# Masked attention, then a shared and top-two routed expert feed-forward

A Trainium2 kernel in raw Bass, and a series of changes to it. Each change is traced through the code, then its result is given.

The kernel runs in three blocks in which every engine has its own instruction stream and semaphores order the streams. The first block handles two attention units per batch: queries are split into high and low parts, stacked by DMA into `q_stack` and `k_stack`, multiplied on the tensor engine into PSUM banks, reduced on the vector engine and exponentiated on the scalar engine. Two shared PSUM banks serve the projections, transposes and router in the order of the `MISC` lists, guarded by `written` and `emptied`. The second block computes the shared expert and builds a slot table that groups token rows by expert into `NT` tiles of 128 rows. The third block gathers each tile, runs its expert, stores the result in `expert_rows`, adds the partner row of each token and scatters to `out`.

## The inputs

The reference program's inputs, by name, type and shape:

~~~text
x: float32 [16, 256, 512]
cond_2048: float32 [16, 512]
L0_cond_Wq: float32 [256, 256]
L0_cond_Wo: float32 [256, 256]
L0_ffn_router_w: float32 [512, 8]
L0_ffn_gate_up_w: float32 [8, 512, 512]
L0_ffn_down_w: float32 [8, 256, 512]
L0_ffn_shared_gate_w: float32 [512, 256]
L0_ffn_shared_up_w: float32 [512, 256]
L0_ffn_shared_down_w: float32 [256, 512]
~~~

## The kernel

This version passes the check below. Parts that the changes do not touch are left out, as marked.

~~~python
from contextlib import ExitStack
import numpy as np
import concourse.bass as bass
from concourse import mybir
ALU = mybir.AluOpType
ACT = mybir.ActivationFunctionType
AX = mybir.AxisListType
F32 = mybir.dt.float32
F32R = mybir.dt.float32r
I32 = mybir.dt.int32
P = 128
BANK = 512
DK = 32
NEG = -1e30
LOWEST = -3.0e38
FIRST, MIDDLE, PENULT, LAST = range(4)
MISC = [("v1", (2, 3), 0), ("proj1", (4, 7), 1), ("prev_sums1", (9,), 0), ("prev_hid0", (10, 14), 1),
        ("max1", (11,), 0),
        ("prev_hid1", (16, 18), 0), ("v0", (19,), 1), ("proj0", (20, 22), 1), ("prev_hidT0", (23,), 0),
        ("sums0", (25,), 0), ("prev_hidT1", (26,), 1), ("max0", (27,), 0), ("prev_router", (28, 30, 31), 0)]
MASKED_AT = {"proj1": 8, "proj0": 23}
EMPTIED_AT = {"proj1": 8, "proj0": 24}
MISC_SETUP = [("wqT", 0), ("p0", 1), ("p1", 0), ("first_v0", 1), ("woT", 0), ("p2", 1), ("first_max0", 0)]
MISC_TAIL = [("tail_sums1", 0), ("tail_hid0", 1), ("tail_hid1", 0), ("tail_hidT0", 0), ("tail_hidT1", 1),
             ("tail_router", 0)]
BANK_OF = dict([(m[0], m[-1]) for m in MISC + MISC_SETUP + MISC_TAIL])
def misc_list(kind):
    return [m for m in MISC
            if not (kind == FIRST and m[0].startswith("prev"))
            and not (kind == PENULT and m[0] == "proj0")
            and not (kind == LAST and m[0] in ("proj0", "proj1", "v0", "max0"))]
def in_bank(uses, name):
    return [m[0] for m in uses if m[-1] == BANK_OF[name]]
def misc_count(b, kind, name):
# ... lines 35 to 41 left out
def setup_count(name):
    return in_bank(MISC_SETUP, name).index(name)
# ... lines 44 to 47 left out
def build(nc, x, cond, wq, wo, router_w, gate_up_w, down_w, sh_gate_w, sh_up_w, sh_down_w, out):
    B, D, T = x.shape
    E, _, F2 = gate_up_w.shape
    I = F2 // 2
    KD = D // P
    KT = T // P
    NQ = T // P
    G = D // P
    TOKENS = B * D
    TT = TOKENS // P
    SCALE = float(DK) ** -0.5
    assert T == BANK and KD == G == 2
    ctx = ExitStack()
    with ctx:
        def sb(name, shape, dt=F32):
            return ctx.enter_context(nc.sbuf_tensor(name, shape, dt))
        def sem(name):
            return ctx.enter_context(nc.semaphore(name))
        bank = [ctx.enter_context(nc.psum_tensor(f"bank{i}", [P, BANK], F32)) for i in range(8)]
        rows_ext = nc.dram_tensor("rows_ext_dram", [TOKENS, 2, T], F32)
        NT = (2 * TOKENS + E * (P - 1)) // P
        CLEARED = -(-NT // 8) * 8 * P
        expert_rows = nc.dram_tensor("expert_rows_dram", [CLEARED, T], F32)
        hidT_dram = nc.dram_tensor("hidT_dram", [B, P, KT, D], F32)
        ident = sb("ident", [P, P])
        logits_all = sb("logits_all", [P, TT, E])
        KI = I // P
        shared_in_hi, shared_in_lo = ([sb(f"shared_in_{part}{i}", [P, KT, I], F32R) for i in range(2)]
                                      for part in ("hi", "lo"))
        shared_out_hi, shared_out_lo = (sb(f"shared_out_{part}", [P, KI, T], F32R) for part in ("hi", "lo"))
        shared_hi, shared_lo = shared_in_hi + [shared_out_hi], shared_in_lo + [shared_out_lo]
        attention = ExitStack()
        ctx.enter_context(attention)
        def sb(name, shape, dt=F32):
            return attention.enter_context(nc.sbuf_tensor(name, shape, dt))
        HPU = 4
        NJ = HPU * NQ
        LEAD = 5
        UNITS = 2 * B
        MASK_NEG = 2.0 ** 102
        R_MASK, R_MAX = 3 * DK, 3 * DK + 1
        K_LOGIT, K_ALL = 3 * DK, R_MAX + 2
        STACK_LOADS, MASK_LOADS, MAX_LOADS, SPLIT_STORES = 16 * 6, 16 * 2, 16 * 2, 16 * 2
        ADDS = 6
# ... lines 92 to 100 left out
        mask_dram = nc.dram_tensor("mask_dram", [2, B, T], F32)
        hi_dram, lo_dram = (nc.dram_tensor(f"{part}_dram", [G, HPU, DK, T], F32) for part in ("hi", "lo"))
# ... lines 103 to 162 left out
        block = attention.enter_context(nc.Block())
        def rows(eng, body):
            body(0, FIRST, 0)
            with eng.Fori(0, (B - 4) // 2) as n:
# ... lines 167 to 171 left out
        def is_int(n, m):
            return isinstance(n, int) and n == m
# ... lines 174 to 178 left out
        def nth(b, par, each):
            return (b - par) // 2 * each + each if isinstance(b, int) else each // 2 * b + (each - each // 2 * par)
        def tail(name):
            return tail_count(B, name)
        def four(m):
            return m[:, :].rearrange("p (k c) -> p k c", c=P)
        def fill_stacks(eng, par, g):
            hi, lo = (part[g, :, :, :].rearrange("h d t -> d h t") for part in (hi_dram, lo_dram))
            for stack, parts in ((k_stack[par][g], (hi, hi, lo)), (q_stack[par][g], (hi, lo, hi))):
                for r, part in enumerate(parts):
                    eng.dma_start(stack[r * DK:(r + 1) * DK, :, :].bitcast(F32), part)\
                        .then_inc(stack_loaded[par][g], 16)
        @block.sync
        def _(sp):
            def passed():
                sp.sem_inc(sp_waits_passed, 1)
            def load_x(b, par):
                if not (isinstance(b, int) and b < 2):
                    sp.wait_ge(qm_ready, 2 * b - 2)
                    passed()
                sp.dma_start(x_row[par][:, :, :], x[bass.ds(b, 1)].rearrange("o (k p) t -> p (o k) t", p=P))\
                    .then_inc(x_loaded[par], 16)
                sp.dma_start(mask_wide[par][:, :], cond[bass.ds(b, 1), :].broadcast_to([P, T]))\
                    .then_inc(wide_loaded[par], 16)
            def clear_rows(b):
                n = CLEARED // B
                r = -(-n // P) + 1
                while n % r:
                    r = r + 1
                dst = expert_rows[bass.ds(b * n, n), :].rearrange("(p r) t -> p r t", r=r)
                sp.dma_start(dst, zero_rows[0:n // r, :].unsqueeze(1).broadcast_to([n // r, r, T]))\
                    .then_inc(rows_cleared, 16)
            def load_heads(g):
                sp.wait_ge(lo_ready, 1)
                for h in range(HPU):
                    for stack, parts in ((k_stack[0][g], (q_hi[g], q_hi[g], q_lo[g])),
                                         (q_stack[0][g], (q_hi[g], q_lo[g], q_hi[g]))):
                        for r, part in enumerate(parts):
                            sp.dma_start(stack[r * DK:(r + 1) * DK, h, :].bitcast(F32),
                                         part[h * DK:(h + 1) * DK, :].bitcast(F32)).then_inc(head_loaded[h], 16)
            def store_split(b, par, g, part):
                u = 2 * b + g
                if part == 0 and not (isinstance(u, int) and u < 2):
                    b2, par2, _ = place(b, par, g, -2)
                    sp.wait_ge(stack_loaded[par2][g], nth(b2, par2, STACK_LOADS))
                    passed()
                ready, src, dst = ((hi_ready, q_hi, hi_dram), (lo_ready, q_lo, lo_dram))[part]
                sp.wait_ge(ready, u + 1)
                passed()
                sp.dma_start(dst[g, :, :, :].rearrange("h d t -> (h d) t"), src[g][:, :].bitcast(F32))\
                    .then_inc(split_stored, 16)
            def load_stacks(b, par, g):
# ... lines 231 to 263 left out
            sp.sem_inc(split_stored, SPLIT_STORES)
            sp.sem_inc(stack_loaded[0][0], STACK_LOADS)
            sp.dma_start(w_nat[:, 0, :, :], wq.rearrange("(m p) d -> p m d", p=P)).then_inc(weights_loaded[0], 16)
            load_x(0, 0)
            sp.dma_start(mask_rows[:, :], cond).then_inc(mask_loaded, 16)
            load_x(1, 1)
            sp.dma_start(w_nat[:, 1, :, :], wo.rearrange("(m p) d -> p m d", p=P)).then_inc(weights_loaded[1], 16)
            sp.dma_start(router_sb[:, :, :], router_w.rearrange("(k p) e -> p k e", p=P)).then_inc(router_loaded, 16)
            sp.wait_ge(zeros_ready, 1)
            sp.wait_ge(mask_split, 1)
            for i, part in enumerate((mask_rows, mask_k)):
                sp.dma_start(mask_dram[i, :, :], part[:, :]).then_inc(mask_stored, 16)
            load_heads(0)
            sp.wait_ge(ones_ready, 5)
            sp.wait_ge(mask_stored, 32)
            load_mask_row(0, 0, 0)
            load_mask_row(0, 0, 1)
            store_split(1, 1, 0, 0)
            store_split(1, 1, 0, 1)
            load_max(0, 0, "first_max0", setup_count("first_max0"))
            def body(b, kind, par):
                for g in range(G):
                    if g == 0 and exists(kind, 1, 3):
                        load_x(b + 2, par)
                    if g == 0 and kind == LAST:
# ... lines 289 to 313 left out
        @block.gpsimd
        def _(pool):
            def passed():
                pool.sem_inc(pool_waits_passed, 1)
            nc.gpsimd.memset(ident[:, :], 0.0).then_inc(ident_cleared, 1)
            pool.wait_ge(ident_cleared, 1)
            nc.gpsimd.affine_select(out=ident[:, :], in_=ident[:, :], compare_op=ALU.not_equal, fill=1.0,
                                    base=0, pattern=[[-1, P]], channel_multiplier=1).then_inc(ident_ready, 1)
            pool.wait_ge(mask_loaded, 16)
            nc.gpsimd.tensor_scalar(mask_k[:, :], mask_rows[:, :], MASK_NEG, -MASK_NEG, ALU.mult, ALU.add)\
                .then_inc(mask_split, 1)
            def lower(b, g):
                u = 2 * b + g
                pool.wait_ge(hi_ready, u + 1)
                passed()
                if is_int(u, 2):
                    for loaded in head_loaded:
                        pool.wait_ge(loaded, STACK_LOADS)
                elif not (isinstance(u, int) and u < 2):
                    pool.wait_ge(split_stored, SPLIT_STORES * (u - 1))
                    passed()
                nc.gpsimd.tensor_tensor(q_lo[g][:, :], qm[:, :], q_hi[g][:, :].bitcast(F32), ALU.subtract)\
                    .then_inc(lo_ready, 1)
            def add_probs(b, g, k, pair):
                u = 2 * b + g
                pool.wait_ge(probs_ready, NJ * u + HPU * k + 2 * pair + 2)
                passed()
                total = key_sum[g][:, 2 * pair:2 * pair + 2, :]
                def probs(k):
                    return probsT[:, HPU * k + 2 * pair:HPU * k + 2 * pair + 2, :]
                if k == 1:
                    if not (isinstance(u, int) and u < 2):
                        pool.wait_ge(normalised, u - 1)
                        passed()
                    nc.gpsimd.tensor_tensor(total, probs(0), probs(1), ALU.add).then_inc(added, 1)
                else:
                    pool.wait_ge(added, ADDS * u + 2 * (k - 2) + pair + 1)
                    passed()
                    nc.gpsimd.tensor_tensor(total, total, probs(k), ALU.add).then_inc(added, 1)
# ... lines 353 to 363 left out
            for n, (hi, lo, raw) in enumerate(zip(shared_hi, shared_lo, shared_raw)):
                pool.wait_ge(shared_hi_ready, n + 1)
                nc.gpsimd.tensor_tensor(lo[:, :, :], raw, hi[:, :, :].bitcast(F32), ALU.subtract)
        @block.tensor
        def _(pe):
            def turn(dst, src, n=P):
                return nc.tensor.transpose(dst, src, ident[0:n, 0:n])
            def turn_blocks(dst, src, ks):
                for k in ks:
                    last = turn(dst[:, k * P:(k + 1) * P], src(k))
                return last
            def share(n, part, parts):
                return range(part * n // parts, (part + 1) * n // parts)
            def turn_weights(m, part, parts, i):
                pe.wait_ge(weights_loaded[i], 16)
                for k in range(KD):
# ... lines 380 to 382 left out
                return last
            def project_q(m, part, parts, b, par, g):
                if part == 0:
                    pe.wait_ge(x_loaded[par], nth(b, par, 16))
# ... lines 387 to 389 left out
                return last
            def turn_values(m, part, parts, b, g):
                if part == 0:
                    pe.wait_ge(hi_ready, 2 * b + g + 1)
                return turn_blocks(m, lambda k: qt[g][:, k * P:(k + 1) * P], share(NQ, part, parts))
            def turn_max(m, part, parts, b, g):
                pe.wait_ge(logits_reduced, NJ * (2 * b + g + 1))
                return turn(m[0:NJ, 0:P], row_max[g][:, :])
            def add_up(m, part, parts, b, g):
                pe.wait_ge(added, ADDS * (2 * b + g + 1))
                for h in range(HPU):
                    last = nc.tensor.matmul(m[h * DK:(h + 1) * DK, :], ones_col[:, :], key_sum[g][:, h, :],
                                            start=True, stop=True)
                return last
            def hidden_half(m, part, parts, b, e):
                for g in share(G, part, parts):
                    pe.wait_ge(normalised, 2 * b + g + 1)
                    last = nc.tensor.matmul(m[:, :], woT[:, g, e * P:(e + 1) * P], ctxn[:, g, :],
                                            start=(g == 0), stop=(g == G - 1))
                return last
            def turn_hidden(m, part, parts, e, copied):
                if part == 0:
                    pe.wait_ge(emptied[BANK_OF[f"prev_hid{e}"]], copied)
                return turn_blocks(m, lambda k: hid[:, e, k * P:(k + 1) * P], share(KT, part, parts))
            def route(m, part, parts, copied):
                for n in share(KD * KT, part, parts):
                    e, k = divmod(n, KT)
# ... lines 417 to 420 left out
                return last
            def use_part(name, count, part, parts, f, *args):
                i = BANK_OF[name]
                if part == 0 and not is_int(count, 0):
# ... lines 425 to 448 left out
            def find_logits(b, par, g, i):
                n = NJ * (2 * b + g) + i
                h, q = divmod(i, NQ)
                if isinstance(n, int) and n < NJ:
                    if q == 0:
                        pe.wait_ge(head_loaded[h], STACK_LOADS)
                elif i == 0:
                    pe.wait_ge(stack_loaded[par][g], nth(b, par, STACK_LOADS))
                if not (isinstance(n, int) and n < 2):
                    pe.wait_ge(logits_reduced, n - 1)
                nc.tensor.matmul(logit_bank[i % 2][:, :], q_stack[par][g][0:K_LOGIT, h, q * P:(q + 1) * P],
                                 k_stack[par][g][0:K_LOGIT, h, :], start=True, stop=True).then_inc(logits_written, 1)
            def find_keys(b, par, g, j):
                n = NJ * (2 * b + g) + j
# ... lines 463 to 468 left out
                nc.tensor.matmul(key_bank[j % 2][:, :], k_stack[par][g][0:K_ALL, h, k * P:(k + 1) * P],
                                 q_stack[par][g][0:K_ALL, h, :], start=True, stop=True).then_inc(keys_written, 1)
            def weigh(b, g, k):
                u = 2 * b + g
                pe.wait_ge(probs_ready, NJ * u + HPU * (k + 1))
                if k == 0 and not (isinstance(u, int) and u < 2):
                    pe.wait_ge(normalised, u - 1)
# ... lines 476 to 489 left out
            use("first_max0", setup_count("first_max0"), turn_max, 0, 0)
            pe.wait_ge(ones_ready, 5)
            for i in range(LEAD):
                find_logits(0, 0, 1, i)
# ... lines 494 to 518 left out
        def _(act):
# ... lines 520 to 523 left out
            def upper(b, g, name, count):
# ... lines 525 to 530 left out
                elif not (isinstance(u, int) and u < 2):
                    act.wait_ge(split_stored, SPLIT_STORES * (u - 1))
                nc.scalar.activation(q_hi[g][:, :], qm[:, :], ACT.Copy).then_inc(hi_ready, 1)
            def upper_max(b, par, g, name, count):
                i = BANK_OF[name]
# ... lines 536 to 555 left out
            def empty_misc(b, kind, par, slot):
                for name, s, _ in misc_list(kind):
# ... lines 558 to 568 left out
                    elif name == "max1":
                        upper_max(b, par, 1, name, c)
                    elif name == "max0":
                        upper_max(b + 1, 1 - par, 0, name, c)
                    elif name.startswith("prev_hidT"):
# ... lines 574 to 576 left out
                        act.wait_ge(hidden_stored, 16 * b)
                        empty(name, c, hid[:, int(name[-1]), :])
            def weights(name, dst):
                empty(name, setup_count(name), dst, lambda m: m[:, :].rearrange("p (k c) -> p k c", k=KD))
            weights("wqT", wqT[:, :, :])
            upper(0, 0, "p0", setup_count("p0"))
            upper(0, 1, "p1", setup_count("p1"))
            empty_values(0, 0, "first_v0", setup_count("first_v0"))
            weights("woT", woT[:, :, :])
            for ready, src, dst in ((hi_ready, q_hi[1], hi_dram), (lo_ready, q_lo[1], lo_dram)):
                act.wait_ge(ready, 2)
                act.dma_start(dst[1, :, :, :].rearrange("h d t -> (h d) t"), src[:, :].bitcast(F32)).then_inc(split_stored, 16)
            act.wait_ge(split_stored, 2 * SPLIT_STORES)
            fill_stacks(act, 0, 1)
            upper(1, 0, "p2", setup_count("p2"))
            upper_max(0, 0, 0, "first_max0", setup_count("first_max0"))
            def body(b, kind, par):
                for s in range(2 * NJ):
                    g, j = divmod(s, NJ)
                    exp(b, g, j)
                    empty_misc(b, kind, par, s)
                    if kind == LAST and g == 1 and j in (4, 8, 12):
                        act.wait_ge(shared_loaded, 48)
                        hi, raw = shared_hi[j // 4 - 1], shared_raw[j // 4 - 1]
                        nc.scalar.activation(hi[:, :, :], raw, ACT.Copy).then_inc(shared_hi_ready, 1)
# ... lines 602 to 609 left out
        def _(dve):
# ... lines 611 to 621 left out
            def mask_q(b, par, g, name, count):
                u = 2 * b + g
                i = BANK_OF[name]
                dve.wait_ge(wide_loaded[par], nth(b, par, 16))
                if not is_int(u, 0):
                    dve.wait_ge(lo_ready, u)
                dve.wait_ge(written[i], count + 1)
                nc.vector.tensor_tensor(qm[:, :], misc[i][:, :], mask_wide[par][:, :], ALU.mult).then_inc(qm_ready, 1)
            def turn_sums(name, count):
                i = BANK_OF[name]
# ... lines 632 to 634 left out
            def invert(name, count, u):
                dve.wait_ge(emptied[BANK_OF[name]], count + 1)
                nc.vector.reciprocal(inv_sum[:, :], sums_turned[:, :, 0]).then_inc(inv_chain, 1)
                dve.wait_ge(inv_chain, 2 * u + 1)
                nc.vector.transpose(inv_wide[:, :], inv_sum[:, :].unsqueeze(2).broadcast_to([P, T // DK, DK]))\
                    .then_inc(inv_chain, 1)
            def normalise(b, g):
                u = 2 * b + g
                dve.wait_ge(inv_chain, 2 * u + 2)
                dve.wait_ge(weighed, NQ * (u + 1))
                nc.vector.tensor_tensor(ctxn[:, g, :], ctx_bank[g][:, :], inv_wide[:, :], ALU.mult).then_inc(normalised, 1)
            def do_misc(b, kind, par, slot):
                g, j = divmod(slot, NJ)
# ... lines 648 to 661 left out
                    lower_max(b1, g1, maxi, misc_count(b, kind, maxi))
                if j == 12 and sums in names:
                    if g == 1 and kind != FIRST:
                        dve.wait_ge(written[BANK_OF["prev_hid1"]], misc_count(b, kind, "prev_hid1") + 1)
                    normalise(bs, gs)
                if slot == 31 and kind != FIRST:
                    i, c = BANK_OF["prev_router"], misc_count(b, kind, "prev_router")
                    dve.wait_ge(written[i], c + 1)
                    nc.vector.tensor_copy(logits_all[:, bass.ds((b - 1) * KD, KD), :],
                                          misc[i][:, 0:KD * E].rearrange("p (k e) -> p k e", k=KD)).then_inc(emptied[i], 1)
            nc.vector.memset(ones_col[:, :], 1.0).then_inc(ones_ready, 1)
            nc.vector.memset(zero_rows[:, :], 0.0).then_inc(zeros_ready, 1)
            for stacks in k_stack:
                for stack in stacks:
                    nc.vector.memset(stack[R_MASK:P, :, :].bitcast(F32), 1.0).then_inc(ones_ready, 1)
            mask_q(0, 0, 0, "p0", setup_count("p0"))
            mask_q(0, 0, 1, "p1", setup_count("p1"))
            mask_q(1, 1, 0, "p2", setup_count("p2"))
            for i in range(NJ):
                reduce(0, 0, i)
            lower_max(0, 0, "first_max0", setup_count("first_max0"))
            for i in range(LEAD):
                reduce(0, 1, i)
            def body(b, kind, par):
                for s in range(2 * NJ):
                    g, j = divmod(s, NJ)
                    du, i = divmod(j + LEAD, NJ)
                    if exists(kind, g, du + 1):
                        bb, _, gg = place(b, par, g, du + 1)
                        reduce(bb, gg, i)
# ... lines 692 to 694 left out
            invert("tail_sums1", tail("tail_sums1"), UNITS - 1)
            dve.wait_ge(written[BANK_OF["prev_hid1"]], misc_count(B - 1, LAST, "prev_hid1") + 1)
            normalise(B - 1, 1)
            i = BANK_OF["tail_router"]
# ... lines 699 to 702 left out
        NOWHERE = 16384
        ROW, PROB, PARTNER, OUT = range(4)
        def sb(name, shape, dt=F32):
            return ctx.enter_context(nc.sbuf_tensor(name, shape, dt))
# ... lines 707 to 711 left out
        slot_table = nc.dram_tensor("slot_table_dram", [P * NT, 4], I32)
        shared = ExitStack()
        ctx.enter_context(shared)
        with shared:
            def rb(name, shape, dt=F32):
                return shared.enter_context(nc.sbuf_tensor(name, shape, dt))
            def fb(name, shape, dt=F32):
                return [rb(f"{name}{i}", shape, dt) for i in range(2)]
            def fsem(name):
                return shared.enter_context(nc.semaphore(name))
# ... lines 722 to 794 left out
            def _(sp):
                def load(b):
                    i = b % 3
                    if b >= 3:
                        sp.wait_ge(tok_lo_ready, 2 * (b - 2))
                    sp.dma_start(tok[i][:, :, :], hidT_dram[b, :, :, :])\
                        .then_inc(tok_loaded[i], 16)
                def load_x(b):
                    i = b % 2
                    if b >= 2:
                        sp.wait_ge(total_ready, 2 * (b - 1))
                    sp.dma_start(x_in[i][:, :, :], x[b].rearrange("(k p) t -> p k t", p=P)).then_inc(x_in_loaded[i], 16)
                def store(b):
                    i = b % 2
                    sp.wait_ge(total_ready, 2 * (b + 1))
                    sp.dma_start(rows_ext[b * D:(b + 1) * D, 1, :].rearrange("(k p) t -> p k t", p=P), total[i][:, :, :])\
                        .then_inc(total_stored[i], 16)
                load(0)
                load(1)
                load_x(0)
                load_x(1)
                sp.wait_ge(pads_ready, 3)
                sp.dma_start(slot_table.rearrange("(p n) c -> p n c", p=P), slot_info[:, :, :]).then_inc(pads_stored, 16)
                load(2)
                for b in range(B):
                    if b + 3 < B:
                        load(b + 3)
                    if b >= 1:
                        store(b - 1)
                        if b + 1 < B:
                            load_x(b + 1)
                sp.wait_ge(scattered, 16 * 2 * TT)
                sp.dma_start(slot_info[:, :, :], slot_table.rearrange("(p n) c -> p n c", p=P)).then_inc(info_loaded, 16)
                store(B - 1)
                for i in range(2):
                    sp.wait_ge(total_stored[i], 8 * B)
                sp.wait_ge(info_loaded, 16)
            @block2.gpsimd
            def _(pool):
                kw = dict(allow_small_or_imprecise_dtypes=True)
                nc.gpsimd.iota(expert_no[:, :, :], [[0, TT], [1, E]], base=0, channel_multiplier=0, **kw)
                nc.gpsimd.iota(tile_no[:, :], [[1, NT]], base=0, channel_multiplier=0, **kw)
                nc.gpsimd.iota(token_no[:, :], [[P, TT]], base=0, channel_multiplier=1, **kw)
                nc.gpsimd.memset(ones[:, :], 1.0).then_inc(constants_ready, 1)
                nc.gpsimd.memset(before_e[:, :, :], 1.0).then_inc(constants_ready, 1)
                pool.wait_ge(constants_ready, 2)
                nc.gpsimd.affine_select(out=earlier[:, :], in_=ones[:, :], compare_op=ALU.is_gt, fill=0.0,
                                        base=0, pattern=[[1, P]], channel_multiplier=-1)
                nc.gpsimd.affine_select(out=before_e[:, :, :], in_=before_e[:, :, :], compare_op=ALU.is_gt, fill=0.0,
                                        base=0, pattern=[[1, E], [-1, E]], channel_multiplier=0)\
                    .then_inc(constants_ready, 1)
                nc.gpsimd.iota(slot_info[:, :, ROW], [[0, NT]], base=0, channel_multiplier=0).then_inc(pads_ready, 1)
                nc.gpsimd.iota(slot_info[:, :, PROB], [[0, NT]], base=0, channel_multiplier=0).then_inc(pads_ready, 1)
                nc.gpsimd.iota(slot_info[:, :, PARTNER:], [[0, NT], [0, 2]], base=NOWHERE, channel_multiplier=0)\
                    .then_inc(pads_ready, 1)
                pool.wait_ge(pads_stored, 16)
                pool.wait_ge(info_ready, 1)
                for c in range(2):
                    for t in range(TT):
                        nc.gpsimd.indirect_dma_start(slot_table[:, :],
                                                     bass.IndirectOffsetOnAxis(ap=table_row[:, c, t:t + 1], axis=0),
                                                     info[:, c, t, :], None).then_inc(scattered, 16)
            @block2.tensor
            def _(pe):
                def products(dst, pairs, start=True, stop=True):
                    for n, (a, b) in enumerate(pairs):
                        last = nc.tensor.matmul(dst, a, b, start=(start and n == 0), stop=(stop and n == len(pairs) - 1))
                    return last
                def gate_up(b):
                    i = b % 2
                    if b >= 2:
                        pe.wait_ge(sh_done, b - 1)
                    for hi, lo, dst in zip(shared_in_hi, shared_in_lo, (gate_bank[i], up_bank[i])):
                        for m in range(KI):
                            cols = slice(m * P, (m + 1) * P)
                            for k in range(KT):
                                if m == 0 and k % 2 == 0:
                                    pe.wait_ge(tok_lo_ready, 2 * b + k // 2 + 1)
                                t_hi, t_lo = tok_hi[i][:, k, :], tok_lo[i][:, k, :]
                                last = products(dst[:, m * D:(m + 1) * D],
                                                ((hi[:, k, cols], t_hi), (hi[:, k, cols], t_lo), (lo[:, k, cols], t_hi)),
                                                k == 0, k == KT - 1)
                    last.then_inc(up_done, 1)
                def down(b):
                    i = b % 2
                    pe.wait_ge(sh_lo_ready, b + 1)
                    for h in range(KD):
                        if b >= 1:
                            pe.wait_ge(total_ready, 2 * b - 1 + h)
                        products(sum_bank[h][:, :],
                                 [(s[i][:, k, h * P:(h + 1) * P], w[:, k, :]) for k in range(KI)
                                  for s, w in ((sh_hi, shared_out_hi), (sh_hi, shared_out_lo), (sh_lo, shared_out_hi))])\
                            .then_inc(shared_done, 1)
                def count_rows():
                    pe.wait_ge(constants_ready, 3)
                    pe.wait_ge(both_ready, 1)
                    flat = both[:, :, :].rearrange("p t e -> p (t e)")
                    nc.tensor.matmul(count_bank[:, 0:TT * E], earlier[:, :], flat, start=True, stop=True)
                    nc.tensor.matmul(count_bank[:, TT * E:2 * TT * E], ones[:, :], flat, start=True, stop=True)\
                        .then_inc(counted, 1)
                for b in range(B):
                    gate_up(b)
                    if b == 1:
                        count_rows()
                    if b >= 1:
                        down(b - 1)
                down(B - 1)
            @block2.scalar
            def _(act):
                def upper_tokens(b):
                    act.wait_ge(tok_loaded[b % 3], 16 * (b // 3 + 1))
                    for h in range(2):
                        if h == 0 and b >= 2:
                            act.wait_ge(up_done, b - 1)
                        nc.scalar.activation(tok_hi[b % 2][:, 2 * h:2 * h + 2, :], tok[b % 3][:, 2 * h:2 * h + 2, :], ACT.Copy)\
                            .then_inc(tok_hi_ready, 1)
                def silu(b):
                    act.wait_ge(up_done, b + 1)
                    if b >= 1:
                        act.wait_ge(sh_done, b)
                    nc.scalar.activation(sgate[:, :, :], gate_bank[b % 2][:, :].rearrange("p (k c) -> p k c", k=KI),
                                         ACT.Silu).then_inc(sgate_done, 1)
                def upper_sh(b):
                    act.wait_ge(sh_done, b + 1)
                    if b >= 2:
                        act.wait_ge(shared_done, 2 * (b - 1))
                    nc.scalar.activation(sh_hi[b % 2][:, :, :], sh[:, :, :], ACT.Copy).then_inc(sh_hi_ready, 1)
                def load_expert(e):
                    act.dma_start(gate_up_sb[:, e * KT:(e + 1) * KT, :],
                                  gate_up_w[e].rearrange("(k p) f -> p k f", p=P)).then_inc(experts_loaded, 16)
                    act.dma_start(down_sb[:, e * KI:(e + 1) * KI, :],
                                  down_w[e].rearrange("(k p) d -> p k d", p=P)).then_inc(experts_loaded, 16)
                upper_tokens(0)
                upper_tokens(1)
                for b in range(B):
                    if b == 1:
                        act.wait_ge(best_ready, 1)
                        nc.scalar.activation(sigm[:, :, :], best[:, :, :], ACT.Exp, scale=-1.0).then_inc(sigm_ready, 1)
                    silu(b)
                    upper_sh(b)
                    if b + 2 < B:
                        upper_tokens(b + 2)
                    if 1 <= b <= E:
                        load_expert(b - 1)
# ... lines 939 to 1077 left out
        with experts:
            def eb(name, shape, dt=F32, n=2):
                return [experts.enter_context(nc.sbuf_tensor(f"{name}{i}", shape, dt)) for i in range(n)]
            def esem(name):
                return experts.enter_context(nc.semaphore(name))
            DEPTH = 6
            AHEAD = 3
# ... lines 1085 to 1102 left out
            h_done = esem("h_done")
            h_turned = esem("h_turned")
            h_copied = esem("h_copied")
            down_done = esem("down_done")
            out_ready = esem("out_ready")
            final_ready = esem("final_ready")
            stored = [esem(f"stored{i}") for i in range(2)]
            final_scattered = [esem(f"final_scattered{i}") for i in range(2)]
            block3 = experts.enter_context(nc.Block())
            def tiles(eng, step):
                for n in range(4):
                    step(n, n % 2)
                last = (NT - 2) // 2
                with eng.Fori(2, last) as n:
                    for i in range(2):
                        step(2 * n + i, i)
                for n in range(2 * last, NT + 3):
                    step(n, n % 2)
            def first(n, m=2):
                return isinstance(n, int) and n < m
            def exists(n):
                return not isinstance(n, int) or 0 <= n < NT
            out_rows = out.rearrange("b d t -> (b d) t")
            @block3.gpsimd
            def _(pool):
                def gather(n):
                    if n >= DEPTH:
                        pool.wait_ge(out_ready, n - DEPTH + 1)
                    nc.gpsimd.indirect_dma_start(rows_in[n % DEPTH][:, :, :].rearrange("p a t -> p (a t)"), None,
                                                 rows_ext.rearrange("r a t -> r (a t)"),
                                                 bass.IndirectOffsetOnAxis(ap=slot_info[:, n, ROW:ROW + 1], axis=0))\
                        .then_inc(gathered[n % DEPTH], 16)
                def gather_partners(n):
                    if n >= 1:
                        pool.wait_ge(stored[(n - 1) % 2], 16 * ((n - 1) // 2 + 1))
                    if n >= 2:
                        pool.wait_ge(final_ready, n - 1)
                    nc.gpsimd.indirect_dma_start(partner_rows[n % 2][:, :], None, expert_rows[:, :],
                                                 bass.IndirectOffsetOnAxis(ap=slot_info[:, n, PARTNER:PARTNER + 1], axis=0),
                                                 bounds_check=NT * P - 1, oob_is_err=False)\
                        .then_inc(partner_gathered[n % 2], 16)
                def scatter(n):
                    pool.wait_ge(final_ready, n + 1)
                    nc.gpsimd.indirect_dma_start(out_rows, bass.IndirectOffsetOnAxis(ap=slot_info[:, n, OUT:OUT + 1], axis=0),
                                                 rows_final[n % 2][:, :], None,
                                                 bounds_check=TOKENS - 1, oob_is_err=False)\
                        .then_inc(final_scattered[n % 2], 16)
                for n in range(AHEAD):
                    gather(n)
                for n in range(2):
                    nc.gpsimd.memset(partner_rows[n][:, :], 0.0).then_inc(partner_cleared, 1)
                pool.wait_ge(partner_cleared, 2)
                for n in range(NT + 2):
                    if n + AHEAD < NT:
                        gather(n + AHEAD)
                    if 0 <= n - 1 < NT:
                        gather_partners(n - 1)
                    if 0 <= n - 2:
                        scatter(n - 2)
                for i in range(2):
                    pool.wait_ge(final_scattered[i], 16 * ((NT + 1 - i) // 2))
            @block3.vector
            def _(dve):
                def scale_rows(n):
                    dve.wait_ge(gathered[n % DEPTH], 16 * (n // DEPTH + 1))
                    if n >= 2:
                        dve.wait_ge(in_turned, n - 1)
                    nc.vector.tensor_scalar(rows_scaled[n % 2][:, :], rows_in[n % DEPTH][:, 0, :],
                                            slot_info[:, n, PROB:PROB + 1].bitcast(F32), None, ALU.mult).then_inc(scaled, 1)
                def combine(n):
                    i = n % 2
                    dve.wait_ge(silu_done, n + 1)
                    if n >= 2:
                        dve.wait_ge(h_turned, n - 1)
                    nc.vector.tensor_tensor(act_h[i][:, :], gated[i][:, :], gu_bank[i][:, I:F2], ALU.mult)\
                        .then_inc(h_done, 1)
                def copy_h(n):
# ... lines 1180 to 1185 left out
                def add_rest(n):
                    dve.wait_ge(down_done, n + 1)
                    if n >= 2:
                        dve.wait_ge(stored[n % 2], 16 * (n // 2))
                    nc.vector.tensor_tensor(rows_out[n % 2][:, :], out_bank[n % 2][:, :], rows_in[n % DEPTH][:, 1, :], ALU.add)\
                        .then_inc(out_ready, 1)
                def add_partner(n):
                    dve.wait_ge(partner_gathered[n % 2], 16 * (n // 2 + 1))
                    if n >= 2:
                        dve.wait_ge(final_scattered[n % 2], 16 * (n // 2))
                    nc.vector.tensor_tensor(rows_final[n % 2][:, :], out_bank[n % 2][:, :], partner_rows[n % 2][:, :], ALU.add)\
                        .then_inc(final_ready, 1)
# ... lines 1198 to 1212 left out
            def _(act):
                def copy_in(n, i):
                    act.wait_ge(in_turned, n + 1)
                    if not first(n):
                        act.wait_ge(gu_done, n - 1)
                    nc.scalar.activation(rows_T[i % 2][:, :, :], inT_bank[i % 2][:, :].rearrange("p (k c) -> p k c", k=KT),
                                         ACT.Copy).then_inc(in_copied, 1)
                def silu(n, i):
                    act.wait_ge(gu_done, n + 1)
                    if not first(n):
                        act.wait_ge(h_done, n - 1)
                    nc.scalar.activation(gated[i % 2][:, :], gu_bank[i % 2][:, 0:I], ACT.Silu).then_inc(silu_done, 1)
                def step(n, i):
                    if exists(n):
                        silu(n, i)
                    if exists(n + 1):
                        copy_in(n + 1, i + 1)
                copy_in(0, 0)
                tiles(act, step)
            @block3.sync
            def _(sp):
                def step(n, i):
                    if exists(n - 2):
                        sp.wait_ge(out_ready, n - 1)
                        sp.sem_inc(sp_waits_passed, 1)
                        sp.dma_start(expert_rows[bass.ds((n - 2) * P, P), :], rows_out[i % 2][:, :])\
                            .then_inc(stored[i % 2], 16)
                tiles(sp, step)
                for i in range(2):
                    sp.wait_ge(stored[i], 16 * ((NT + 1 - i) // 2))
            @block3.tensor
            def _(pe):
                pe.wait_ge(experts_loaded, 2 * E * 16)
                def expert(n):
                    return pe.value_load(tile_expert[0:1, bass.ds(n, 1)], min_val=0, max_val=E - 1)
                def turn_in(n, i):
                    pe.wait_ge(scaled, n + 1)
                    if not first(n):
                        pe.wait_ge(in_copied, n - 1)
                    for k in range(KT):
                        last = nc.tensor.transpose(inT_bank[i % 2][:, k * P:(k + 1) * P],
                                                   rows_scaled[i % 2][:, k * P:(k + 1) * P], ident[:, :])
# ... lines 1255 to 1283 left out
                def step(n, i):
                    if exists(n):
                        gate_up(n, i, expert(n))
                    elif exists(n - 1):
                        turn_h(n - 1, i - 1)
                    if exists(n + 1):
                        turn_in(n + 1, i + 1)
                    if exists(n - 1):
                        down(n - 1, i - 1, expert(n - 1))
                turn_in(0, 0)
                tiles(pe, step)
_INS = ["x", "cond_2048", "L0_cond_Wq", "L0_cond_Wo", "L0_ffn_router_w", "L0_ffn_gate_up_w", "L0_ffn_down_w",
        "L0_ffn_shared_gate_w", "L0_ffn_shared_up_w", "L0_ffn_shared_down_w"]
def kernel(**inputs):
# ... lines 1298 to 1302 left out
    for name in _INS:
        a = np.ascontiguousarray(inputs[name])
        arrays[f"in_{name}"] = a
        args.append(nc.dram_tensor(f"in_{name}", a.shape, mybir.dt.from_np(a.dtype), kind="ExternalInput").ap())
    shape = inputs["x"].shape
    args.append(nc.dram_tensor("out_0", shape, F32, kind="ExternalOutput").ap())
# ... lines 1309 to 1312 left out
~~~

## The check

Each version is built for the chip and then run in the instruction-level simulator with its race detector on. The run must end, and the outputs must be finite and agree with the reference within bounds. A version can fail by a data race (a PSUM bank conflict among them), a semaphore race, a deadlock, NaN or inf, wrong values, a read of memory that it has not written, or a refusal by the build. The simulator fills memory that was never written with NaN and refuses most reads of bytes that still belong to an earlier tile.

## Change 1, to the kernel above

~~~diff
--- before.py
+++ after.py
@@ -65,9 +65,8 @@
             return ctx.enter_context(nc.semaphore(name))
         bank = [ctx.enter_context(nc.psum_tensor(f"bank{i}", [P, BANK], F32)) for i in range(8)]
         rows_ext = nc.dram_tensor("rows_ext_dram", [TOKENS, 2, T], F32)
-        NT = (2 * TOKENS + E * (P - 1)) // P
-        CLEARED = -(-NT // 8) * 8 * P
-        expert_rows = nc.dram_tensor("expert_rows_dram", [CLEARED, T], F32)
+        NT = -(-(2 * TOKENS + E * (P - 1)) // (4 * P)) * 4
+        expert_rows = nc.dram_tensor("expert_rows_dram", [NT * P, T], F32)
         hidT_dram = nc.dram_tensor("hidT_dram", [B, P, KT, D], F32)
         ident = sb("ident", [P, P])
         logits_all = sb("logits_all", [P, TT, E])
@@ -201,7 +200,7 @@
                 sp.dma_start(mask_wide[par][:, :], cond[bass.ds(b, 1), :].broadcast_to([P, T]))\
                     .then_inc(wide_loaded[par], 16)
             def clear_rows(b):
-                n = CLEARED // B
+                n = NT * P // B
                 r = -(-n // P) + 1
                 while n % r:
                     r = r + 1
@@ -1112,11 +1111,10 @@
             def tiles(eng, step):
                 for n in range(4):
                     step(n, n % 2)
-                last = (NT - 2) // 2
-                with eng.Fori(2, last) as n:
+                with eng.Fori(2, NT // 2 - 1) as n:
                     for i in range(2):
                         step(2 * n + i, i)
-                for n in range(2 * last, NT + 3):
+                for n in range(NT - 2, NT + 3):
                     step(n, n % 2)
             def first(n, m=2):
                 return isinstance(n, int) and n < m
@@ -1155,12 +1153,12 @@
                 for n in range(NT + 2):
                     if n + AHEAD < NT:
                         gather(n + AHEAD)
+                    if 0 <= n - 2:
+                        scatter(n - 2)
                     if 0 <= n - 1 < NT:
                         gather_partners(n - 1)
-                    if 0 <= n - 2:
-                        scatter(n - 2)
                 for i in range(2):
-                    pool.wait_ge(final_scattered[i], 16 * ((NT + 1 - i) // 2))
+                    pool.wait_ge(final_scattered[i], 8 * NT)
             @block3.vector
             def _(dve):
                 def scale_rows(n):
@@ -1239,7 +1237,7 @@
                             .then_inc(stored[i % 2], 16)
                 tiles(sp, step)
                 for i in range(2):
-                    sp.wait_ge(stored[i], 16 * ((NT + 1 - i) // 2))
+                    sp.wait_ge(stored[i], 8 * NT)
             @block3.tensor
             def _(pe):
                 pe.wait_ge(experts_loaded, 2 * E * 16)
~~~

The change rounds `NT` up to a multiple of four, sizes `expert_rows` from it, simplifies the bounds of `tiles` and the closing waits, and issues `scatter(n - 2)` before `gather_partners(n - 1)`. Two things are to be checked: whether the calls of `clear_rows` together cover all `NT * P` rows of `expert_rows`, and whether `final_ready` can reach `n - 1` before `gather_partners(n - 1)` is issued.

`clear_rows(b)` zeroes `n = NT * P // B` rows starting at `b * n`. With `D` equal to 256, `NT * P` is 512 * (B + c), where c is 127 * E / 512 rounded up, so n is 512 + 512 * c / B, rounded down. Sixteen batches and eight experts, for example, give c = 2, n = 576, `r` = 6 and 96 partitions, and 16 * 576 = 9216 = 72 * 128. With one call per batch these cover the tensor, and `bounds_check=NT * P - 1` ends every gather there.

`scatter(n - 2)` waits for `final_ready` n - 1, which `add_partner(n - 2)` supplies. That call needs `gather_partners(n - 2)`, issued one trip earlier, and scatters up to tile n - 4, issued two trips earlier. `gather_partners(n - 1)` raises only `partner_gathered` for tile n - 1, read by the later `add_partner(n - 1)`, so no circle forms.

With `NT` even, `tiles` runs 0 to 3, 4 to NT - 3, then NT - 2 onward. Each parity receives NT / 2 increments of 16, which is `8 * NT`.

Verdict: it passes the check.

Result: the version passed the check.

## Change 2, on top of change 1

~~~diff
--- before.py
+++ after.py
@@ -187,6 +187,14 @@
                 for r, part in enumerate(parts):
                     eng.dma_start(stack[r * DK:(r + 1) * DK, :, :].bitcast(F32), part)\
                         .then_inc(stack_loaded[par][g], 16)
+        def load_heads(eng, g, heads):
+            eng.wait_ge(lo_ready, 1)
+            for h in heads:
+                for stack, parts in ((k_stack[0][g], (q_hi[g], q_hi[g], q_lo[g])),
+                                     (q_stack[0][g], (q_hi[g], q_lo[g], q_hi[g]))):
+                    for r, part in enumerate(parts):
+                        eng.dma_start(stack[r * DK:(r + 1) * DK, h, :].bitcast(F32),
+                                      part[h * DK:(h + 1) * DK, :].bitcast(F32)).then_inc(head_loaded[h], 16)
         @block.sync
         def _(sp):
             def passed():
@@ -207,14 +215,6 @@
                 dst = expert_rows[bass.ds(b * n, n), :].rearrange("(p r) t -> p r t", r=r)
                 sp.dma_start(dst, zero_rows[0:n // r, :].unsqueeze(1).broadcast_to([n // r, r, T]))\
                     .then_inc(rows_cleared, 16)
-            def load_heads(g):
-                sp.wait_ge(lo_ready, 1)
-                for h in range(HPU):
-                    for stack, parts in ((k_stack[0][g], (q_hi[g], q_hi[g], q_lo[g])),
-                                         (q_stack[0][g], (q_hi[g], q_lo[g], q_hi[g]))):
-                        for r, part in enumerate(parts):
-                            sp.dma_start(stack[r * DK:(r + 1) * DK, h, :].bitcast(F32),
-                                         part[h * DK:(h + 1) * DK, :].bitcast(F32)).then_inc(head_loaded[h], 16)
             def store_split(b, par, g, part):
                 u = 2 * b + g
                 if part == 0 and not (isinstance(u, int) and u < 2):
@@ -272,7 +272,7 @@
             sp.wait_ge(mask_split, 1)
             for i, part in enumerate((mask_rows, mask_k)):
                 sp.dma_start(mask_dram[i, :, :], part[:, :]).then_inc(mask_stored, 16)
-            load_heads(0)
+            load_heads(sp, 0, (0, 1))
             sp.wait_ge(ones_ready, 5)
             sp.wait_ge(mask_stored, 32)
             load_mask_row(0, 0, 0)
@@ -585,6 +585,7 @@
             for ready, src, dst in ((hi_ready, q_hi[1], hi_dram), (lo_ready, q_lo[1], lo_dram)):
                 act.wait_ge(ready, 2)
                 act.dma_start(dst[1, :, :, :].rearrange("h d t -> (h d) t"), src[:, :].bitcast(F32)).then_inc(split_stored, 16)
+            load_heads(act, 0, (2, 3))
             act.wait_ge(split_stored, 2 * SPLIT_STORES)
             fill_stacks(act, 0, 1)
             upper(1, 0, "p2", setup_count("p2"))
~~~

The change moves `load_heads` out of the sync block, gives it an engine and a list of heads, and issues heads 2 and 3 from the scalar queue. Two things are to be checked: whether every `head_loaded[h]` reaches `STACK_LOADS` before `q_hi[0]` and `q_lo[0]` are rewritten, and whether the scalar queue reaches its `load_heads` without waiting on work that needs those heads.

`load_heads` issues six DMAs per head, three into each stack, and each adds 16 to `head_loaded[h]`. That is 96, exactly `STACK_LOADS`, with heads 0 and 1 from `sp` and heads 2 and 3 from `act`. By the Trainium skill, "DMA: Bandwidth & Descriptors", the full count means the data has landed, whichever queue issued it. `lower(1, 0)` waits for all four counts before it rewrites `q_lo[0]`. `upper(1, 0, ...)` likewise waits for all four counts of `head_loaded`, whose totals are unchanged, before it rewrites `q_hi[0]`.

Before its call the scalar queue empties `wqT`, `first_v0` and `woT`, runs `upper` for units 0 and 1, and waits for `hi_ready` and `lo_ready` at 2. `lower` for those units waits only on `hi_ready`. The tensor engine first needs head 2 at index 8 of `find_logits`, behind index 7, which waits for `logits_reduced` at 6. Every `reduce` stands behind `mask_q(1, 1, 0, "p2")`, and `MISC_SETUP` lists `woT` ahead of `p2`. The scalar queue's inputs are thus written before head 2 is awaited.

Verdict: it passes the check.

Result: the version passed the check.

## Change 3, on top of change 1

~~~diff
--- before.py
+++ after.py
@@ -65,8 +65,9 @@
             return ctx.enter_context(nc.semaphore(name))
         bank = [ctx.enter_context(nc.psum_tensor(f"bank{i}", [P, BANK], F32)) for i in range(8)]
         rows_ext = nc.dram_tensor("rows_ext_dram", [TOKENS, 2, T], F32)
-        NT = -(-(2 * TOKENS + E * (P - 1)) // (4 * P)) * 4
-        expert_rows = nc.dram_tensor("expert_rows_dram", [NT * P, T], F32)
+        NT = (2 * TOKENS + E * (P - 1)) // P
+        CLEARED = -(-NT // 8) * 8 * P
+        expert_rows = nc.dram_tensor("expert_rows_dram", [CLEARED, T], F32)
         hidT_dram = nc.dram_tensor("hidT_dram", [B, P, KT, D], F32)
         ident = sb("ident", [P, P])
         logits_all = sb("logits_all", [P, TT, E])
@@ -200,7 +201,7 @@
                 sp.dma_start(mask_wide[par][:, :], cond[bass.ds(b, 1), :].broadcast_to([P, T]))\
                     .then_inc(wide_loaded[par], 16)
             def clear_rows(b):
-                n = NT * P // B
+                n = CLEARED // B
                 r = -(-n // P) + 1
                 while n % r:
                     r = r + 1
~~~

The change computes `NT` by floor division again and sizes and clears `expert_rows` by `CLEARED`, leaving `tiles` and the closing waits as they are. Two things are to be checked: whether `tiles` visits every tile exactly once, with the right parity, for the resulting `NT`, and whether `stored[i]` and `final_scattered[i]` each total the `8 * NT` waited for.

`(2 * TOKENS + E * (P - 1)) // P` is 4B + E - 1 for up to 128 experts, odd for an even E. `Fori(2, NT // 2 - 1)` then ends with tile NT - 4, while the closing loop begins at NT - 2. `step(NT - 3)` is never called on the scalar, sync or tensor engine.

The scalar engine thereby lacks `silu(NT - 3)` and `copy_in(NT - 2)`, and the tensor engine lacks `gate_up(NT - 3)`. Next, `silu(NT - 2)` waits for `gu_done` at NT - 1, where tiles 0 to NT - 4 have given NT - 3. Its next increment is `gate_up(NT - 2)`. After `copy_in(n)` the scalar engine's next work is `silu(n)`, which itself awaits `gate_up(n)`, so only `in_copied` at n + 1 can order `gate_up(n)`. It needs NT - 1 and has NT - 2. The next `copy_in` stands behind the blocked `silu`: the circle closes.

The closing waits are a second fault. An odd `NT` gives `final_scattered` totals of 8 * NT + 8 and 8 * NT - 8, never `8 * NT`, but those waits stand after all tiles.

Verdict: it deadlocks.

Result: the version deadlocked.

~~~text
DeadlockException: Deadlock detected!
simulate(): machine quiescent with 5 timeline(s) still parked — deadlock:
  Core 0: ACT waits for PE, PE waits for ACT.
  The program has branches, so an instruction said to be still to come may never run.
  Core 0: ACT is stuck at I-8928 (EventSemaphore, just before kernel.py:1223): gu_done (Sem195) is 68 and must be >= 70. PE I-9554 (Matmult, kernel.py:1263) would add 1, but comes 11 instructions after I-9514, where PE is stuck; 1 more instruction would add to it.
  Core 0: PE is stuck at I-9514 (EventSemaphore, just before kernel.py:1263): in_copied (Sem194) is 69 and must be >= 70. ACT I-8932 (Activation, kernel.py:1217) would add 1, but comes 3 instructions after I-8928, where ACT is stuck.
[cut]
~~~
